# A change to a kernel

A Trainium2 kernel in Tile. Each change is traced through the code before it is run; then its result is given, and at the end why.

## The inputs

The reference program's inputs, by name, type and shape:

~~~text
x: float32 [8, 256, 32, 32]
L0_conv_g1: float32 [256]
L0_conv_b1: float32 [256]
L0_conv_wq: float32 [256, 256]
L0_conv_bq: float32 [256]
L0_conv_wk: float32 [256, 256]
L0_conv_bk: float32 [256]
L0_conv_wv: float32 [1024, 256]
L0_conv_bv: float32 [1024]
L0_conv_wp: float32 [256, 1024]
L0_conv_bp: float32 [256]
L0_conv_g2: float32 [256]
L0_conv_b2: float32 [256]
L0_conv_w1: float32 [1024, 256]
L0_conv_bb1: float32 [1024]
L0_conv_w2: float32 [256, 1024]
L0_conv_bb2: float32 [256]
L1_conv_w1: float32 [64, 256]
L1_conv_bn1_g: float32 [64]
L1_conv_bn1_b: float32 [64]
L1_conv_bn1_m: float32 [64]
L1_conv_bn1_v: float32 [64]
L1_conv_woff: float32 [27, 64, 3, 3]
L1_conv_boff: float32 [27]
L1_conv_w2: float32 [64, 64, 3, 3]
L1_conv_dcn_b: float32 [64]
L1_conv_bn2_g: float32 [64]
L1_conv_bn2_b: float32 [64]
L1_conv_bn2_m: float32 [64]
L1_conv_bn2_v: float32 [64]
L1_conv_w3: float32 [256, 64]
L1_conv_bn3_g: float32 [256]
L1_conv_bn3_b: float32 [256]
L1_conv_bn3_m: float32 [256]
L1_conv_bn3_v: float32 [256]
L2_conv_weights: float32 [256, 256, 3, 3]
L2_conv_gamma: float32 [256]
L2_conv_beta: float32 [256]
L3_conv_w_cv1: float32 [128, 256, 3, 3]
L3_conv_bn1_g: float32 [128]
L3_conv_bn1_b: float32 [128]
L3_conv_bn1_m: float32 [128]
L3_conv_bn1_v: float32 [128]
L3_conv_w_dw: float32 [128, 1, 3, 3]
L3_conv_b_dw: float32 [128]
L3_conv_ln_g: float32 [128]
L3_conv_ln_b: float32 [128]
L3_conv_w_inp: float32 [128, 128]
L3_conv_b_inp: float32 [128]
L3_conv_w_off: float32 [128, 72]
L3_conv_b_off: float32 [72]
L3_conv_w_msk: float32 [128, 36]
L3_conv_b_msk: float32 [36]
L3_conv_w_out: float32 [128, 256]
L3_conv_b_out: float32 [256]
L3_conv_bn2_g: float32 [256]
L3_conv_bn2_b: float32 [256]
L3_conv_bn2_m: float32 [256]
L3_conv_bn2_v: float32 [256]
~~~

## The kernel

This version passes the check below. Parts that the changes do not touch are left out, as marked.

~~~python
from contextlib import ExitStack
import concourse.bass as bass
import concourse.tile as tile
from concourse import mybir
from concourse.masks import make_identity
from concourse._compat import with_exitstack
F32 = mybir.dt.float32
BF16 = mybir.dt.bfloat16
I32 = mybir.dt.int32
I16 = mybir.dt.int16
AF = mybir.ActivationFunctionType
ALU = mybir.AluOpType
# ... lines 13 to 15 left out
P = 128
# ... lines 17 to 23 left out
DH, HID = NH * HD, 1024
# ... lines 25 to 60 left out
class Order:
# ... lines 62 to 65 left out
    def add(self, engine, time, rank, after, f=None, take=(), give=(), lag=LAG, kind=None):
# ... lines 67 to 75 left out
    def run(self, emit=True):
        busy, waiting, table = {}, {}, None
# ... lines 78 to 81 left out
        while True:
            best = None
            for engine, ps in waiting.items():
                for p in ps:
                    start = max(busy.get(engine, 0.0), p["ready"])
# ... lines 87 to 118 left out
def conv_seq_kernel(ctx: ExitStack, tc: tile.TileContext, d: dict, out: bass.AP):
# ... lines 120 to 122 left out
    const = ctx.enter_context(tc.tile_pool(name="const", bufs=1))
# ... lines 124 to 171 left out
    wide = const.tile([P, 2, HID], F32, name="wide")
    with ExitStack() as s0:
# ... lines 174 to 176 left out
        wv = wide
# ... lines 178 to 193 left out
        yp = s0.enter_context(tc.tile_pool(name="a_y", bufs=1))
# ... lines 195 to 202 left out
        ps_s = s0.enter_context(tc.tile_pool(name="ps_s", bufs=4, space=PSUM))
# ... lines 204 to 295 left out
        def project_v(b, g, i):
            if i == 0:
                vss[b, g] = vp.tile([P, NT, 256], F32, name="v")
            ps = bank()
            for mt in (2 * i, 2 * i + 1):
                for t in range(2):
                    for c in range(2):
                        k0 = mt * P + c * 64
                        nc.tensor.matmul(
                            ps[c * 64 : (c + 1) * 64, (mt % 2) * 256 : (mt % 2 + 1) * 256], ys[b][:, t, k0 : k0 + 64],
                            wv[:, t, g * 256 : (g + 1) * 256], start=t == 0, stop=t == 1,
                        )
            nc.scalar.copy(vss[b, g][:, 2 * i : 2 * i + 2, :], ps.rearrange("p (m c) -> p m c", c=256))
# ... lines 309 to 326 left out
            ps = bank() if j % 2 else ps_s.tile([P, HALF], F32, name="sc")
# ... lines 328 to 337 left out
            line = sp.tile([32, P], F32, name="line", bufs=1)
# ... lines 339 to 353 left out
            ps = ps_s.tile([P, HALF], F32, name="sc")
# ... lines 355 to 369 left out
            eng = nc.vector if m == blocks[-1] and pair else nc.gpsimd
            if kt == 1:
                sums[m, pair] = ap.tile([P, 2, HALF], F32, name="esum")
                eng.tensor_add(sums[m, pair], es.pop((m, 0, pair)), es.pop((m, 1, pair)))
            elif kt > 1:
                eng.tensor_add(sums[m, pair], sums[m, pair], es.pop((m, kt, pair)))
            if kt == NT - 1:
                outs[m, pair] = op.tile([P, HALF], F32, name="o")
                nc.scalar.copy(outs[m, pair], avs.pop((m, pair)))
        rows, inv_d = {}, {}
        def totals(m):
            ps = bank()
            for j in range(4):
                nc.tensor.matmul(ps[32 * j : 32 * j + 32, :], ones[:, 0:32], sums[m, j // 2][:, j % 2, :], start=True, stop=True)
            return ps
        def total(m):
            ps = totals(m)
            rows[m] = sp.tile([P, HALF], F32, name="r", bufs=1)
            nc.scalar.copy(rows[m], ps)
        def narrow(m):
            row = rows[m]
            rows[m] = sp.tile([P, 16], F32, name="r16")
            for j in range(4):
                nc.sync.dma_start(rows[m][32 * j : 32 * j + 32, :], row[32 * j : 32 * j + 1, :].rearrange("o (p c) -> o p c", c=16))
        def invert(m):
            nc.vector.reciprocal(rows[m], rows[m])
        def put(m):
            inv_d[m] = ld.tile([4, HALF], F32, name="inv_d")
            nc.sync.dma_start(inv_d[m].rearrange("j (p c) -> (j p) c", c=16), rows[m])
        def lay(m):
            wide_rows = sp.tile([P, 2, HALF], F32, name="r64", bufs=1)
            for j in range(4):
                r0 = j % 2 * HD
                nc.sync.dma_start(wide_rows[r0 : r0 + HD, j // 2, :], inv_d[m][j].partition_broadcast(HD))
            rows[m] = wide_rows
        def scale(m, pair):
            b, g, h = m
            nc.gpsimd.tensor_mul(outs[m, pair], rows[m][:, pair, :], outs[m, pair])
        def total_last(m):
            ps = totals(m)
            rows[m] = sp.tile([P, HALF], F32, name="r", bufs=1)
            for i in range(4):
                cols = slice(i * P, (i + 1) * P)
                nc.vector.reciprocal(rows[m][:, cols], ps[:, cols])
        def make_pick():
            pick = qp.tile([P, HALF], F32, name="u")[:, 0:256].rearrange("p (a o) -> p a o", a=2)
            nc.vector.memset(pick, 0.0)
            for j in range(4):
                nc.vector.memset(pick[32 * j : 32 * j + 1, j // 2, j % 2 * HD : (j % 2 + 1) * HD], 1.0)
            rows["pick"] = pick
        def scale_last(m, pair):
            b, g, h = m
            ps = bank()
            nc.tensor.matmul(ps, rows["pick"][:, pair, :], rows[m], start=True, stop=True)
            nc.vector.tensor_mul(outs[m, pair], ps, outs[m, pair])
        def add_projected(b, g, t, h):
            ps = bank()
            for i in range(2):
                for c in range(2):
                    o0 = t * P + c * 64
                    nc.tensor.matmul(
                        ps[c * 64 : (c + 1) * 64, :], wp[:, 2 * g + i, o0 : o0 + 64],
                        outs[(b, g, h), i], start=i == 0, stop=i == 1,
                    )
            xs = x[:, t, b, h * HALF : (h + 1) * HALF]
            if g == 0:
                nc.vector.scalar_tensor_tensor(xs, ps, bpv[:, t : t + 1], xs, ALU.add, ALU.add)
            else:
                nc.vector.tensor_add(xs, ps, xs)
            if g == 3:
                nc.vector.bn_stats(stats[:, 1, t, 2 * b + h, :], xs)
        groups = [(b, g) for b in range(B) for g in range(4)]
        blocks = [(b, g, h) for b, g in groups for h in range(2)]
        nblk = len(blocks)
        steps = NT * nblk
        AHEAD = NT + 3
        work = {}
        def plan(step, place, f, *args):
            work.setdefault((step, place), []).append(lambda: f(*args))
        for n, (b, g) in enumerate(groups):
            t0 = n * 2 * NT
# ... lines 451 to 463 stand in the diff
            if n % 2 == 0 and n + 2 < len(groups):
                b_, g2 = groups[n + 2][0], groups[n + 2][1] // 2
                for i in range(4):
                    plan(t0 + (8, 9, 10, 14)[i], 1, project_qk, b_, g2, i)
                    at = t0 + (9, 11, 14, 17)[i]
                    plan(at, 0, split, b_, g2, i, 0)
                    plan(at, 2, split, b_, g2, i, 1)
                    plan(t0 + (10, 12, 16, 18)[i], 0, split, b_, g2, i, 2)
        for n, m in enumerate(blocks):
            b, g, h = m
            t1_ = (n + 1) * NT
            if m == blocks[-1]:
                plan(t1_, 0, total_last, m)
                plan(t1_ - 4, 0, make_pick)
                for pair in range(2):
                    plan(t1_ + 5 + pair, 0, scale_last, m, pair)
            else:
                plan(t1_ + 3, 1, total, m)
                at = 6 if n + 2 == nblk else 8
                plan(t1_ + 4, 2, narrow, m)
                plan(t1_ + (5 if at == 6 else 6), 0, invert, m)
                plan(t1_ + at - 1, 2, put, m)
                plan(t1_ + at, 2, lay, m)
                for pair in range(2):
                    plan(t1_ + at + 2, pair, scale, m, pair)
            for t in range(2):
                at = (7, 10) if m == blocks[-1] else (9, 10) if m == blocks[-2] else (13, 15)
                plan(t1_ + at[t], 1, add_projected, b, g, t, h)
            if m == blocks[-1]:
                plan(t1_ + 1, 0, nc.scalar.activation, w.tile([P, 1], F32, name="root"), eps, AF.Sqrt)
            plan(t1_ - AHEAD, 0, enter_max, m)
        def step(t):
            ne, nm = divmod(t + 1, NT), divmod(t + AHEAD, NT)
            def found(i):
                if nm[0] < nblk:
                    (score_max if nm[0] else score_max_first)(blocks[nm[0]], nm[1], i)
            if 0 <= t + 1 < steps:
                for j in range(4):
                    exps(blocks[ne[0]], ne[1], j)
            for pair in range(2):
                found(pair)
                if 0 <= t < steps:
                    attend(blocks[t // NT], t % NT, pair)
            found(2)
            for place in range(3):
                for f in work.pop((t, place), ()):
                    f()
            found(3)
        with tc.manual_schedule(engines={mybir.EngineType.PE, mybir.EngineType.Activation, mybir.EngineType.DVE, mybir.EngineType.Pool}):
            for t in range(2):
                for h in range(2):
                    normed(0, t, h)
            nc.scalar.dma_start(wv, d["wvT"].rearrange("(t p) o -> p t o", p=P))
            nc.gpsimd.dma_start(wp, d["wpT"].rearrange("(t p) o -> p t o", p=P))
            nc.gpsimd.dma_start(bv, d["bv"].rearrange("(t p) -> p t", p=P))
            for t in range(2):
                bias(t)
            for i in range(4):
                project_qk(0, 0, i)
                which, h = QK[i]
                for j in range(4):
# ... lines 525 to 532 stand in the diff
                for i in range(8):
                    stack(0, 0, pair, i, (nc.sync, nc.gpsimd))
            for t in range(-AHEAD, steps + 2 * NT):
                step(t)
            assert not work
    acc_d = dram.tile([B, P, 2, N], I16, name="acc_d")
    keep = ctx.enter_context(tc.tile_pool(name="keep", bufs=1))
    kept = keep.tile([P, 18 * P], F32, name="kept")
    wc = kept.rearrange("p (t k o) -> p t k o", t=2, k=9)
    ac0 = wide[:, 0, :].bitcast(I16).rearrange("p (t n) -> p t n", t=2)
    scaling = const.tile([P, 2], F32, name="scaling")
    with ExitStack() as s1_:
        w = s1_.enter_context(tc.tile_pool(name="b_w", bufs=1))
        w1 = wide
        w2 = kept[:, 0 : 8 * C].rearrange("p (t o) -> p t o", o=C)
        nc.sync.dma_start(w2, d["w2T"].rearrange("(t p) o -> p t o", p=P))
        c1 = w.tile([P, 2, CB], F32, name="c1")
        nc.sync.dma_start(c1, d["l1_w1T"].rearrange("(t p) o -> p t o", p=P))
        woff = w.tile([P, 6, 32], F32, name="woff")
        nc.gpsimd.memset(woff, 0.0)
        for ky in range(3):
            for h in range(2):
                nc.sync.dma_start(woff[h * CB : (h + 1) * CB, ky, 0:27], d["l1_woff"][:, 3 * ky + h, :])
        nc.sync.dma_start(woff[0:CB, 3:6, 0:27], d["l1_woff"][:, 2:9:3, :])
        boff = w.tile([P, 1], F32, name="boff")
        nc.gpsimd.memset(boff, 0.0)
        for i in range(4):
            nc.sync.dma_start(boff[32 * i : 32 * i + 27, :], d["vec"][0:27, COL["boff"] : COL["boff"] + 1])
        c3 = w.tile([P, C], F32, name="c3")
        twice = w.tile([P, 4], F32, name="twice")
        for h in range(2):
            nc.sync.dma_start(c3[h * CB : (h + 1) * CB, :], d["l1_w3T"])
            for i, (src, j) in enumerate(((bn_s, BN_L1A), (bn_t, BN_L1A), (bn_s, BN_L1B), (shift_dcn, 0))):
                nc.scalar.copy(twice[h * CB : (h + 1) * CB, i : i + 1], src[:CB, j : j + 1])
        wd = w.tile([P, 5, CB], F32, name="wd")
        nc.sync.dma_start(wd[:, 0:4, :], d["l1_w2"][0:512].rearrange("(t p) o -> p t o", p=P))
        for h in range(2):
            nc.sync.dma_start(wd[h * CB : (h + 1) * CB, 4, :], d["l1_w2"][512:576])
        grid = w.tile([P, NT, K2, 2], F32, name="grid1")
        nc.sync.dma_start(grid, d["grid1"])
        h1 = w.tile([P, PF], F32, name="h1")
        nc.gpsimd.memset(h1, 0.0)
        ones = w.tile([P, 1], F32, name="ones")
        nc.vector.memset(ones, 1.0)
        ws = w.tile([P, 2, 9, C], BF16, name="ws")
        xbs = [w.tile([P, 2, PF], BF16, name=f"xb{i}") for i in range(2)]
        for t in xbs:
            nc.gpsimd.memset(t, 0.0)
        sb = s1_.enter_context(tc.tile_pool(name="b_sb", bufs=2))
        hp = s1_.enter_context(tc.tile_pool(name="b_h", bufs=10))
        one = s1_.enter_context(tc.tile_pool(name="b_one", bufs=1))
        gp = s1_.enter_context(tc.tile_pool(name="b_g", bufs=3))
        pm = s1_.enter_context(tc.tile_pool(name="b_pm", bufs=2, space=PSUM))
        po = s1_.enter_context(tc.tile_pool(name="b_po", bufs=1, space=PSUM))
        pl = s1_.enter_context(tc.tile_pool(name="b_pl", bufs=3, space=PSUM))
        pw = s1_.enter_context(tc.tile_pool(name="b_pw", bufs=1, space=PSUM))
        pc = s1_.enter_context(tc.tile_pool(name="b_pc", bufs=1, space=PSUM))
        def bank():
            return pl.tile([P, 512], F32, name="pl")
        near_p = pw.tile([P, 512], F32, name="near_p")
        sizes = one.tile([P, HALF], F32, name="h2").rearrange("p (t o) -> p t o", t=2)
        work = Order(y=2, pm=2, hid=10, po=1, pl=3, idx=2, wts=2, g=3, near=2, samp=2, pc=1, ac=2)
        T = {}
        def piece(key, engine, time, rank, after, f, *args, take=(), give=(), lag=Order.LAG):
            T[key] = work.add(engine, time, rank, [T[a] for a in after if a in T], lambda: f(*args), take, give, lag)
        ys, hids, pss = {}, {}, {}
        def normed(b, h):
            ys[b, h] = sb.tile([P, 2, HALF], F32, name="y")
            cols = slice(h * HALF, (h + 1) * HALF)
            for t in range(2):
                nc.vector.tensor_scalar(ys[b, h][:, t, :], x[:, t, b, cols], s2[:, t : t + 1], t2[:, t : t + 1], ALU.mult, ALU.add)
        def signs(t, i):
            if i == 0:
                pss["w", t] = gp.tile([P, 9, C], F32, name="g"), sizes[:, t, :]
                nc.sync.dma_start(pss["w", t][0], d["l2_w"][t * P : (t + 1) * P])
            wf, size = pss["w", t]
            if 0 < i < 4:
                ks = slice(3 * i - 3, 3 * i)
                nc.scalar.activation(ws[:, t, ks], wf[:, ks], AF.Sign)
                nc.scalar.activation(wf[:, ks], wf[:, ks], AF.Abs)
# ... lines 613 to 965 left out
    with ExitStack() as s3_:
# ... lines 967 to 1074 left out
        def depthwise(b, h, k):
# ... lines 1076 to 1079 left out
            else:
                dst = pixels(S["d", b, h] if k < 8 else wide[:, 0, cols(h)])
# ... lines 1082 to 1085 left out
        def centered(b, h):
            S["z", b, h] = bank3()
            nc.tensor.matmul(S["z", b, h], center, wide[:, 0, cols(h)], start=True, stop=True)
        def centered_copy(b, h, i):
# ... lines 1090 to 1093 left out
            else:
                nc.scalar.copy(wide[:, 1, cols(h)], S.pop(("z", b, h)))
# ... lines 1096 to 1110 left out
                nc.tensor.matmul(S["is", b, h][:, j * QP : (j + 1) * QP], pick[r, j, :], S["rs", b][r, :], start=True, stop=True)
        def scaled(b, h):
            ce = wide[:, 1, cols(h)]
            nc.vector.tensor_mul(ce, S.pop(("is", b, h)), ce)
        def gelu(b, h):
            nc.scalar.activation(wide[:, 0, cols(h)], wide[:, 1, cols(h)], AF.Gelu, bias=col("ln_b"), scale=col("ln_g"))
        def offsets3(b, h):
            S["o", b, h] = bank3()
            for t in range(4):
                nc.tensor.matmul(
                    S["o", b, h][:, t * 108 : (t + 1) * 108], wide[:, 0, (4 * h + t) * P : (4 * h + t + 1) * P], wom, start=True, stop=True,
# ... lines 1122 to 1504 left out
def _layout(inputs):
# ... lines 1506 to 1540 left out
    a = {
        "x": i["x"],
        "wqT": heads32(l0["wq"]).T, "wkT": heads32(l0["wk"]).T, "wvT": l0["wv"].T, "wpT": l0["wp"].T,
        "bv": l0["bv"], "w1T": l0["w1"].T, "w2T": l0["w2"].T,
# ... lines 1545 to 1570 left out
~~~

## The check

Each version is built for the chip and then run in the instruction-level simulator with its race detector on. The run must end, and the outputs must be finite and agree with the reference within bounds. A version can fail by a data race, a semaphore race, a deadlock, NaN or inf, wrong values, a read of memory that it has not written, or a refusal by the build. The simulator fills memory that was never written with NaN and refuses most reads of bytes that still belong to an earlier tile. Tile gives a tile its slot at its first write; tiles of one tag take their slots in the order in which the code first writes them, while other ready work may be reordered; a deadlock over slots is found when the kernel is built. The race detector takes semaphore waits and drains, with what follows from them, as order. Queue order serves between TensorE's matmuls and transposes, except in the row-tile case below; on another engine it does not order a compute instruction's write after an earlier compute instruction's read, whatever the distance. It also counts as data races, when nothing orders them, two engines on one PSUM bank and 32-partition quadrant, reads included; two matmuls from different row tiles of one tiling mode into one bank and quadrant; and two Pool instructions in which different Q7 cores both read or both write the same 16 partitions, the cores being counted from each operand's start partition. A wait on an engine's compute instruction covers its earlier compute instructions. Most reads of SBUF or PSUM bytes last written under another tensor's name are refused, padding included.

## Change 1, to the kernel above

~~~diff
--- before.py
+++ after.py
@@ -451,13 +451,13 @@
             nxt = groups[n + 1] if n + 1 < len(groups) else None
             if nxt:
                 for i in range(4):
-                    plan(t0 + (0, 1, 2, 9 if n % 2 else 4)[i], 1, project_v, *nxt, i)
+                    plan(t0 + (0, 1, 2, 9 if n % 2 else 12)[i], 1, project_v, *nxt, i)
                     plan(t0 + 9 + i, 0, spread, *nxt, i)
                 for pair in range(2):
                     for i in range(8):
                         plan(t0 + (1, 1, 2, 2, 2, 3, 3, 3)[i] + 4 * pair, 2, stack, *nxt, pair, i)
                 if nxt == groups[-1]:
-                    plan(t0 + 8, 2, nc.sync.dma_start, wide, d["w1T"].rearrange("(t p) o -> p t o", p=P))
+                    plan(t0 + 13, 2, nc.sync.dma_start, wide, d["w1T"].rearrange("(t p) o -> p t o", p=P))
             if g == 2 and b + 1 < B:
                 for i in range(4):
                     plan(t0 + 5 + i // 2, i % 2, normed, b + 1, i // 2, i % 2)
@@ -525,8 +525,10 @@
                     dst = (qs, ks)[which][0][32 * j : 32 * j + KD, h * HALF : (h + 1) * HALF]
                     (nc.gpsimd if j % 2 else nc.sync).dma_start(dst, parts[i][0][j * KD : (j + 1) * KD, :])
                 split(0, 0, i, 0)
+            project_v(0, 0, 0)
             for i in range(4):
-                plan(2 * i - 9, 1, project_v, 0, 0, i)
+                if i:
+                    plan((-3, -2, -1)[i - 1], 1, project_v, 0, 0, i)
                 split(0, 0, i, 1)
                 split(0, 0, i, 2)
             for pair in range(2):
~~~

### Trace

1. Hunk by hunk.
 - Hunk 1a: `project_v(*nxt, 3)` for even n moves from t0+4 to t0+12, place 1. It touches one `bank()` PSUM tile, `ys[b]`, `wv` (= `wide`) and `vss[nxt]`.
 - Hunk 1b: the load of `w1T` into `wide` moves from t0+8 to t0+13, place 2, on `nc.sync`.
 - Hunk 2: `project_v(0, 0, 0)` is emitted directly in the prologue. Its i = 1, 2, 3 move from steps -7, -5, -3 to -3, -2, -1.

2. Constants. `ac0` views 1024 fp32 words as I16 `(t n)` with t = 2, so N = 1024 and NT = 8. Then `AHEAD` = 11, a group spans 16 steps and t0 = 16n. The number of groups is 4B, so `groups[-1]` is `nxt` at n = 4B-2, which is even.

3. Is `wide` overwritten while still read as `wv`? At n = 4B-2 the last `project_v` is at t0+12, place 1. The DMA is recorded at t0+13, place 2, as a write to the same tile `wide`, so Tile makes it wait for the matmuls. No later `project_v` exists, because the last n has `nxt = None`. `w1` is read only in the next phase. This is closed by the new `plan(t0 + 13, 2, ...)`.

4. Hunk 2, first trips. `range(-AHEAD, ...)` starts at -11, so steps -3, -2, -1 are visited and `assert not work` holds. `vss[0, 0]` is created by i == 0 in the prologue, before i = 1..3. `attend(blocks[0], 0, pair)` runs at t = 0, by which time all eight row tiles have been emitted. The four `normed(0, t, h)` calls and the `wv` DMA precede the prologue call. Each `ps` is written and copied within one call, so no bank is held across steps by this function.

5. Is v ready for later groups? Group n+1 attends from t0+16, and mt 6 and 7 come from t0+12. The i = 0 write, which takes the v slot, stays at t0+0, so slot turnover of `vp` is unchanged.

6. What else does the late `project_v` read? Its stationary operand is `ys[b][:, t, k0 : k0 + 64]`. Who replaces `ys`? `if g == 2 and b + 1 < B:` plans `normed(b + 1, i // 2, i % 2)` at `t0 + 5 + i // 2`. For b = 0, g = 2 gives n = 2 and t0 = 32. `normed(1, ...)` runs at steps 37 and 38. `nxt` is (0, 3), and `project_v(0, 3, 3)` formerly ran at 36, one step before. It now runs at 44, after both.

7. Do `ys[0]` and `ys[1]` share storage? The pool is `yp = s0.enter_context(tc.tile_pool(name="a_y", bufs=1))`. The line that allocates from it is left out, so the tag is not visible. With one tag for both, there is one slot. The old placing fits that: the last `project_qk` of b = 0 is planned at n = 0, so the read at step 36 was the last of `ys[0]`, and 37 is the first write of `ys[1]`.

8. One slot, followed through. DVE's `normed(1, 0, 0)` at step 37 is the first write of `ys[1]` and needs the release of `ys[0]`, which includes the PE matmuls of step 44. The block is under `tc.manual_schedule` with PE, Activation, DVE and Pool, so PE cannot take step 44 early. At step 40 (t0+8), `project_qk(1, 0, 0)` on PE reads `ys[1]`, needing `normed`. The cycle is: DVE `normed` at 37 waits for PE at 44; PE at 44 stands behind PE at 40; PE at 40 waits for DVE at 37. Score matmuls between also need DVE to free their banks. The build would find this slot deadlock.

9. Could it be otherwise? With per-batch names under `bufs=1`, the two tiles would be separate and step 44 would read intact data. With a single tile rewritten in place, step 44 would read batch 1 values as batch 0, giving wrong values. The printed dictionary-style use `ys[b]` and the pool of one buffer favour the first reading.

10. Other collisions at t0+12. `split` runs there at place 0 and `project_qk` at t0+14; neither writes `wide` or v. The SP queue's new wait at t0+13 is on PE work already emitted, and closes.

11. Weighing. Hunk 2 and the DMA move hold. The delayed read of `ys[0]` past `normed(1, ...)` is the serious point. It depends on a hidden allocation, but the old order was exactly tight around it. The forecast is a slot deadlock at build, with a pass if the batches own separate tiles.

Verdict before the run: it deadlocks (chance of passing: 27 in 100).

### Result

The version deadlocked.

~~~text
DeadlockException: Deadlock detected!
Tile y_2414 (needed by I-2415, InstActivation from kernel.py::243) is waiting for a slot of tag 'y' (without tag= or offset=, a tile's tag is its name) of pool 'a_y' (bufs=1); all of that tag's slots are held by y_231.
Tile sc_2489 (needed by I-2490, InstMatmult from kernel.py::356) is waiting for a slot of tag 'sc' (without tag= or offset=, a tile's tag is its name) of pool 'ps_s' (bufs=4); all of that tag's slots are held by sc_2444, sc_2447, sc_2451, sc_2454.
If the tiles on a line above must be live at the same time, raise bufs= for their tag or give some of them another tag.
  line 1569, in kernel: with tile.TileContext(nc) as tc:
~~~

## Trying a fix

Step 8 found it: `y_231` is `ys[0]`, and `y_2414` is the batch 1 tile that `normed` writes. The message names Activation where that step has DVE, and the full `sc` slots probably stop PE first. Only the placing with `g == 2` and a following batch is at fault.

~~~diff
--- before.py
+++ after.py
@@ -452,5 +452,5 @@
             if nxt:
                 for i in range(4):
-                    plan(t0 + (0, 1, 2, 9 if n % 2 else 12)[i], 1, project_v, *nxt, i)
+                    plan(t0 + (0, 1, 2, 9 if n % 2 else 4 if g == 2 and b + 1 < B else 12)[i], 1, project_v, *nxt, i)
                     plan(t0 + 9 + i, 0, spread, *nxt, i)
                 for pair in range(2):
~~~

The last read of `ys[0]` returns to step 36, before `normed` at 37, so its slot can be released. Other even groups keep t0+12, including the final one, whose `wide` load stays behind it at t0+13. Odd groups read the new batch's tile after its writes. No slot is added. The remaining risk is a fault in the prologue move or the later copies that the deadlock hid. Chance of passing: 90 in 100.

The patched version passed the check.

The run confirms that step 36 for the read removes the deadlock; no chip was used. It does not test the prologue hunk alone. The patch cures the fault and gives up only the later placing where `g == 2` and another batch follows. "Odd groups read the new batch's tile" is false for `g == 1`, which stays in its batch. That `normed` writes `y_2414`, and why the `sc` slots stay full, rest on left-out lines; that a matmul waits for an `sc` slot stands in the message.

## Why change 1 failed

Tile gives a tile its slot at its first write, and under `tc.manual_schedule` each listed engine keeps the written order. With one slot for both batches, the new tile's first write waits for every read of the old tile, also for one written later. Here Activation stands at that write, PE stands at a matmul that waits for an `sc` slot, and the late read stands behind that matmul. That the `sc` slots wait in turn for work behind Activation's stalled write is inferred, since those lines are left out. Before the change, `project_v` at `t0 + 4` stood ahead of `normed` at `t0 + 5` wherever the batch changed.

On a chip. The build stops while the instructions are being ordered, so no program exists and nothing reaches a chip.

The trace in hindsight. The trace's forecast was right. Steps 6 to 8 decided it: 37 for `normed`, 44 for the late read, one slot for y. Step 8 is false in "DVE's `normed(1, 0, 0)`" and in "DVE `normed` at 37": the blocked write is an InstActivation. Its link "PE at 44 stands behind PE at 40" is not the one reported: PE stops at a matmul waiting for an sc slot, likely before `project_qk` at 40. Its "need DVE to free their banks" rested on left-out lines, and the engine that the message shows stalled beside PE is Activation. Step 9 left the tag open; the message settles it as 'y' with bufs=1, and the patched version, with the read back at 36, passed.

To carry over. When a read is moved later in a manually ordered schedule, find the step at which the next tile to take the same slot is first written. Write the last read of the old tile before it, or show that the reading engine can reach that read without waiting for the new tile's write or for work queued behind it. Count this for every group, including the one where the batch changes.
